# Full two-layer pre-norm GNN kernel in raw Bass: edge-softmax attention over sorted edges, then three SAGE layers, in barrier-separated phases

A Trainium2 kernel in raw Bass, reviewed for correctness before it was run.

## The reference

~~~python
import numpy as np
import jax
import jax.numpy as jnp
def _softmax(x, axis=-1):
    return jax.nn.softmax(x, axis=axis)
def _gelu(x):
    return jax.nn.gelu(x, approximate=True)
def _silu(x):
    return jax.nn.silu(x)
def _sigmoid(x):
    return jax.nn.sigmoid(x)
def _layernorm(x, axis=-1, eps=1e-05):
    m = jnp.mean(x, axis=axis, keepdims=True)
    v = jnp.var(x, axis=axis, keepdims=True)
    return (x - m) / jnp.sqrt(v + eps)
def _scatter_add(tgt, idx, src, axis=0):
    return tgt.at[idx].add(src)
def _segment_sum(src, seg, n):
    return jax.ops.segment_sum(src, seg, n)
kernel_name = 'mk_gnn_preln_d2_gnn_r8_53603a'
def setup_inputs(seed: int=0):
    np.random.seed(seed)
    _w = jnp.asarray
    def _rec_inputs():
        import jax
        import jax.numpy as jnp
        _gk = jax.random.key(seed)
        x = -0.0003713 + 1 * jax.random.normal(jax.random.fold_in(_gk, 1), (6250, 256), jnp.float32)
        src = jax.random.randint(jax.random.fold_in(_gk, 2), (100000,), 0, 6250, jnp.int32)
        dst = jax.random.randint(jax.random.fold_in(_gk, 3), (100000,), 0, 6250, jnp.int32)
        _o = jnp.argsort(dst, stable=True)
        src = src[_o]
        dst = dst[_o]
        edge_attr_16 = -0.00010739 + 0.99994 * jax.random.normal(jax.random.fold_in(_gk, 12), (100000, 16), jnp.float32)
        edge_attr_4 = jax.random.uniform(jax.random.fold_in(_gk, 13), (100000, 4), jnp.float32, 0.0, 1)
        return (x, src, dst, edge_attr_16, edge_attr_4)
    x, src, dst, edge_attr_16, edge_attr_4 = _rec_inputs()
    def _L0_gnn_setup():
        import jax, jax.numpy as jnp
        import numpy as np
        N = 6250
        E = 100000
        IN_DIM = 256
        H = 8
        D = 32
        T = 4
        F = 16
        NEG_SLOPE = 0.2
        key = jax.random.key(seed)
        ks = jax.random.split(key, 9)
        feat = jax.random.normal(ks[0], (N, IN_DIM), dtype=jnp.float32)
        e_pro = jax.random.normal(ks[1], (E, F), dtype=jnp.float32)
        mask = jax.random.uniform(ks[2], (E, T), dtype=jnp.float32)
        W_n = jax.random.normal(ks[3], (IN_DIM, H * D), dtype=jnp.float32) * (1.0 / np.sqrt(IN_DIM))
        attn_l = jax.random.normal(ks[4], (H, D, T), dtype=jnp.float32) * 0.1
        attn_r = jax.random.normal(ks[5], (H, D, T), dtype=jnp.float32) * 0.1
        attn_m = jax.random.normal(ks[6], (H, F, T), dtype=jnp.float32) * 0.1
        src = jax.random.randint(ks[7], (E,), 0, N, dtype=jnp.int32)
        dst = jax.random.randint(ks[8], (E,), 0, N, dtype=jnp.int32)
        return {'feat': feat, 'e_pro': e_pro, 'mask': mask, 'W_n': W_n, 'attn_l': attn_l, 'attn_r': attn_r, 'attn_m': attn_m, 'src': src, 'dst': dst}
    _L0_gnn_all = _L0_gnn_setup()
    _L0_gnn_in = {k: v for k, v in _L0_gnn_all.items() if k in ('W_n', 'attn_l', 'attn_r', 'attn_m')}
    del _L0_gnn_all
    def _L1_gnn_setup():
        import jax, jax.numpy as jnp
        import numpy as np
        N = 6250
        E = 37500
        D = 256
        EPS_NORM = 1e-12
        EPS_LN = 1e-05
        def sage_conv(x, src, dst, pW, pb, lW, lb, rW):
            msg = jax.nn.relu(x @ pW + pb)[src]
            agg = jax.ops.segment_sum(msg, dst, num_segments=N)
            deg = jax.ops.segment_sum(jnp.ones((src.shape[0],), msg.dtype), dst, num_segments=N)
            mean = agg / jnp.maximum(deg, 1.0)[:, None]
            out = mean @ lW + lb + x @ rW
            nrm = jnp.maximum(jnp.linalg.norm(out, axis=-1, keepdims=True), EPS_NORM)
            return out / nrm
        key = jax.random.key(seed)
        ks = jax.random.split(key, 20)
        s = np.float32(1.0 / np.sqrt(D))
        inp = {'x': jax.random.normal(ks[0], (N, D), jnp.float32), 'edge_index': jax.random.randint(ks[1], (2, E), 0, N, dtype=jnp.int64)}
        i = 2
        for l in range(3):
            inp[f'pW{l}'] = jax.random.normal(ks[i + 0], (D, D), jnp.float32) * s
            inp[f'pb{l}'] = jax.random.normal(ks[i + 1], (D,), jnp.float32) * s
            inp[f'lW{l}'] = jax.random.normal(ks[i + 2], (D, D), jnp.float32) * s
            inp[f'lb{l}'] = jax.random.normal(ks[i + 3], (D,), jnp.float32) * s
            inp[f'rW{l}'] = jax.random.normal(ks[i + 4], (D, D), jnp.float32) * s
            i += 5
        inp['ln_w'] = jnp.ones((D,), jnp.float32)
        inp['ln_b'] = jnp.zeros((D,), jnp.float32)
        return inp
    _L1_gnn_all = _L1_gnn_setup()
    _L1_gnn_in = {k: v for k, v in _L1_gnn_all.items() if k in ('pW0', 'pb0', 'lW0', 'lb0', 'rW0', 'pW1', 'pb1', 'lW1', 'lb1', 'rW1', 'pW2', 'pb2', 'lW2', 'lb2', 'rW2', 'ln_w', 'ln_b')}
    del _L1_gnn_all
    return {'x': x, 'src': src, 'dst': dst, 'edge_attr_16': edge_attr_16, 'edge_attr_4': edge_attr_4, 'L0_gnn_W_n': _L0_gnn_in['W_n'], 'L0_gnn_attn_l': _L0_gnn_in['attn_l'], 'L0_gnn_attn_r': _L0_gnn_in['attn_r'], 'L0_gnn_attn_m': _L0_gnn_in['attn_m'], 'L1_gnn_pW0': _L1_gnn_in['pW0'], 'L1_gnn_pb0': _L1_gnn_in['pb0'], 'L1_gnn_lW0': _L1_gnn_in['lW0'], 'L1_gnn_lb0': _L1_gnn_in['lb0'], 'L1_gnn_rW0': _L1_gnn_in['rW0'], 'L1_gnn_pW1': _L1_gnn_in['pW1'], 'L1_gnn_pb1': _L1_gnn_in['pb1'], 'L1_gnn_lW1': _L1_gnn_in['lW1'], 'L1_gnn_lb1': _L1_gnn_in['lb1'], 'L1_gnn_rW1': _L1_gnn_in['rW1'], 'L1_gnn_pW2': _L1_gnn_in['pW2'], 'L1_gnn_pb2': _L1_gnn_in['pb2'], 'L1_gnn_lW2': _L1_gnn_in['lW2'], 'L1_gnn_lb2': _L1_gnn_in['lb2'], 'L1_gnn_rW2': _L1_gnn_in['rW2'], 'L1_gnn_ln_w': _L1_gnn_in['ln_w'], 'L1_gnn_ln_b': _L1_gnn_in['ln_b']}
def reference(x, src, dst, edge_attr_16, edge_attr_4, L0_gnn_W_n, L0_gnn_attn_l, L0_gnn_attn_r, L0_gnn_attn_m, L1_gnn_pW0, L1_gnn_pb0, L1_gnn_lW0, L1_gnn_lb0, L1_gnn_rW0, L1_gnn_pW1, L1_gnn_pb1, L1_gnn_lW1, L1_gnn_lb1, L1_gnn_rW1, L1_gnn_pW2, L1_gnn_pb2, L1_gnn_lW2, L1_gnn_lb2, L1_gnn_rW2, L1_gnn_ln_w, L1_gnn_ln_b):
    import jax
    import jax.numpy as jnp
    def _L0_gnn_ref(feat, e_pro, mask, W_n, attn_l, attn_r, attn_m, src, dst):
        import jax, jax.numpy as jnp
        import numpy as np
        N = 6250
        E = 100000
        IN_DIM = 256
        H = 8
        D = 32
        T = 4
        F = 16
        NEG_SLOPE = 0.2
        feat_src = (feat @ W_n).reshape(N, H, D)
        el = jnp.einsum('nhd,hdt->nht', feat_src, attn_l)
        er = jnp.einsum('nhd,hdt->nht', feat_src, attn_r)
        em = jnp.einsum('ef,hft->eht', e_pro, attn_m)
        left = jnp.einsum('eht,et->eh', el[src], mask)
        right = jnp.einsum('eht,et->eh', er[dst], mask)
        em_e = jnp.einsum('eht,et->eh', em, mask)
        e = (left + right + em_e) / 3.0
        e = jnp.where(e > 0, e, NEG_SLOPE * e)
        e_max = jax.ops.segment_max(e, dst, num_segments=N)
        e_exp = jnp.exp(e - e_max[dst])
        e_sum = jax.ops.segment_sum(e_exp, dst, num_segments=N)
        a = e_exp / e_sum[dst]
        msg = feat_src[src] * a[:, :, None]
        rst = jax.ops.segment_sum(msg, dst, num_segments=N)
        return rst.reshape(N, H * D)
    def _L1_gnn_ref(x, edge_index, pW0, pb0, lW0, lb0, rW0, pW1, pb1, lW1, lb1, rW1, pW2, pb2, lW2, lb2, rW2, ln_w, ln_b):
        import jax, jax.numpy as jnp
        import numpy as np
        N = 6250
        E = 37500
        D = 256
        EPS_NORM = 1e-12
        EPS_LN = 1e-05
        def sage_conv(x, src, dst, pW, pb, lW, lb, rW):
            msg = jax.nn.relu(x @ pW + pb)[src]
            agg = jax.ops.segment_sum(msg, dst, num_segments=N)
            deg = jax.ops.segment_sum(jnp.ones((src.shape[0],), msg.dtype), dst, num_segments=N)
            mean = agg / jnp.maximum(deg, 1.0)[:, None]
            out = mean @ lW + lb + x @ rW
            nrm = jnp.maximum(jnp.linalg.norm(out, axis=-1, keepdims=True), EPS_NORM)
            return out / nrm
        src, dst = (edge_index[0], edge_index[1])
        h = jax.nn.silu(sage_conv(x, src, dst, pW0, pb0, lW0, lb0, rW0))
        h = jax.nn.silu(sage_conv(h, src, dst, pW1, pb1, lW1, lb1, rW1))
        h = sage_conv(h, src, dst, pW2, pb2, lW2, lb2, rW2)
        mu = jnp.mean(h, axis=-1, keepdims=True)
        var = jnp.mean(jnp.square(h - mu), axis=-1, keepdims=True)
        return (h - mu) * jax.lax.rsqrt(var + EPS_LN) * ln_w + ln_b
    edge_index = jnp.stack([src, dst])
    h = jnp.maximum(_layernorm(x, axis=-1), 0.0)
    x = x + _L0_gnn_ref(h, edge_attr_16, edge_attr_4, L0_gnn_W_n, L0_gnn_attn_l, L0_gnn_attn_r, L0_gnn_attn_m, src, dst)
    h = jnp.maximum(_layernorm(x, axis=-1), 0.0)
    x = x + _L1_gnn_ref(h, edge_index, L1_gnn_pW0, L1_gnn_pb0, L1_gnn_lW0, L1_gnn_lb0, L1_gnn_rW0, L1_gnn_pW1, L1_gnn_pb1, L1_gnn_lW1, L1_gnn_lb1, L1_gnn_rW1, L1_gnn_pW2, L1_gnn_pb2, L1_gnn_lW2, L1_gnn_lb2, L1_gnn_rW2, L1_gnn_ln_w, L1_gnn_ln_b)
    return x
_drawn_inputs = setup_inputs
def setup_inputs(seed=0):
    import zlib
    import numpy as np
    out = dict(_drawn_inputs(seed))
    spreads = {'L1_gnn_ln_w': (1.0, 0.2), 'L1_gnn_ln_b': (0.0, 0.1)}
    factors = {'edge_attr_16': 4.733,
     'edge_attr_4': 5.395,
     'L0_gnn_attn_l': 5.309,
     'L0_gnn_attn_r': 7.568,
     'L0_gnn_attn_m': 4.495,
     'L1_gnn_pb0': 8.0,
     'L1_gnn_lb0': 4.752}
    for name, (base, spread) in spreads.items():
        noise = np.random.default_rng([zlib.crc32(name.encode()), seed]).standard_normal(out[name].shape)
        drawn = base * np.exp(spread * noise) if base else spread * noise
        out[name] = jnp.asarray(drawn.astype(out[name].dtype))
    for name, factor in factors.items():
        out[name] = (out[name] * factor).astype(out[name].dtype)
    return out
~~~

## The kernel

A first version; none has passed the check yet.

The kernel computes both residual GNN layers on one core. Edges are sorted by destination and walked in 98 chunks of 1024. Source rows are gathered by indirect DMA, and each chunk is summed into its 128-node blocks by a one-hot matmul, with a running maximum per node to keep the softmax stable. The node side goes in seven groups of seven blocks: layer norm or L2 norm, transposes, projections, and message tables kept in DRAM. Each phase has its own semaphores, cleared behind a barrier, and large SBUF regions are shared between phases.

~~~python
import numpy as np
import concourse.bass as bass
from concourse import mybir
from contextlib import ExitStack
fp32 = mybir.dt.float32
int32 = mybir.dt.int32
ALU = mybir.AluOpType
ACT = mybir.ActivationFunctionType
AX = mybir.AxisListType
P = 128
N, E, D = 6250, 100000, 256
HEADS, HD, KINDS, FEATS = 8, 32, 4, 16
LAYERS = 3
BLOCKS = -(-N // P)
TILES = 8
CHUNK = TILES * P
CHUNKS = -(-E // CHUNK)
SLOTS = 2
ROUNDS = CHUNKS // SLOTS
assert CHUNKS == ROUNDS * SLOTS
PAIRS = CHUNKS + BLOCKS - 1
GROUP = 7
GROUPS = BLOCKS // GROUP
assert BLOCKS == GROUP * GROUPS
HW = HD + 1
WIDE = HEADS * HW
ROW = WIDE + HEADS * KINDS
MAXC, LASTC, ONEC = WIDE, WIDE + HEADS, WIDE + HEADS + 1
SUMC = ONEC + 1
FAR = 1.0e30
LN_EPS = 1e-5
NORM_EPS = 1e-12
SLOPE = 0.2
class Mem:
    pass
def phase(nc, name, sems):
    stack = ExitStack()
    made = {s: nc.alloc_semaphore(f"{name}_{s}") for s in sems.split()}
    def clear():
        nc.clear_and_free_semaphores(list(made.values()))
        nc.all_engine_barrier()
    stack.callback(clear)
    block = stack.enter_context(nc.Block())
    return stack, block, made
def hold(eng, sem, value):
    eng.wait_ge(sem, value)
    eng.nop(nofuse=True)
def group_rows(ap):
    return ap.rearrange("(g j p) d -> g p j d", p=P, j=GROUP)
def setup(nc, m, a):
    stack, block, s = phase(nc, "setup", "zeroed iota loaded tr_w wt_done fold done_v dv")
    with stack:
        @block.gpsimd
        def _(pool):
            nc.gpsimd.iota(m.iota_row[:], [[1, P]], base=0, channel_multiplier=0,
                           allow_small_or_imprecise_dtypes=True)
            nc.gpsimd.iota(m.iota_blk[:], [[P, BLOCKS]], base=0, channel_multiplier=1,
                           allow_small_or_imprecise_dtypes=True)
            nc.gpsimd.iota(m.blk0[:], [[P, BLOCKS]], base=0, channel_multiplier=0,
                           allow_small_or_imprecise_dtypes=True)
            nc.gpsimd.iota(m.ident[:], [[1, P]], base=0, channel_multiplier=-1,
                           allow_small_or_imprecise_dtypes=True).then_inc(s["iota"], 1)
        @block.sync
        def _(sp):
            sp.dma_start(m.w_node[:, :, 0:D], a["L0_gnn_W_n"].rearrange("(k p) n -> p k n", p=P)).then_inc(s["loaded"], 16)
            sp.dma_start(m.attn_edge[:], a["L0_gnn_attn_m"].rearrange("h f t -> f h t")).then_inc(s["loaded"], 16)
            for l in range(LAYERS):
                for half, w in ((0, f"L1_gnn_pW{l}"), (1, f"L1_gnn_rW{l}")):
                    sp.dma_start(m.w_pr[:, l, :, half * D:(half + 1) * D],
                                 a[w].rearrange("(k p) n -> p k n", p=P)).then_inc(s["loaded"], 16)
                for half, w in ((0, f"L1_gnn_pb{l}"), (1, f"L1_gnn_lb{l}")):
                    sp.dma_start(m.bias[:, l, half * D:(half + 1) * D],
                                 a[w][None, :].to_broadcast([P, D])).then_inc(s["loaded"], 16)
                sp.dma_start(m.w_l[:, l], a[f"L1_gnn_lW{l}"].rearrange("(k p) n -> p k n", p=P)).then_inc(s["loaded"], 16)
            sp.dma_start(m.ln_w[:], a["L1_gnn_ln_w"][None, :].to_broadcast([P, D])).then_inc(s["loaded"], 16)
            sp.dma_start(m.ln_b[:], a["L1_gnn_ln_b"][None, :].to_broadcast([P, D])).then_inc(s["loaded"], 16)
        @block.scalar
        def _(act):
            act.dma_start(m.src[:], a["src"]).then_inc(s["loaded"], 16)
            act.dma_start(m.dst[:], a["dst"]).then_inc(s["loaded"], 16)
            act.dma_start(m.nxt[:], a["dst_next"]).then_inc(s["loaded"], 16)
            act.dma_start(m.ends[:], a["chunk_ends"]).then_inc(s["loaded"], 16)
            act.wait_ge(s["zeroed"], 1)
            for side, w in ((0, "L0_gnn_attn_l"), (1, "L0_gnn_attn_r")):
                for h in range(HEADS):
                    at = (h % 4) * HD
                    col = side * HEADS * KINDS + h * KINDS
                    act.dma_start(m.attn_diag[at:at + HD, h // 4, col:col + KINDS], a[w][h]).then_inc(s["loaded"], 16)
        loads = 16 * (2 + 5 * LAYERS + 2 + 4 + 2 * HEADS)
        @block.vector
        def _(dve):
            nc.vector.memset(m.attn_diag[:], 0.0).then_inc(s["zeroed"], 1)
            nc.vector.memset(m.eps_ln[:], LN_EPS)
            nc.vector.memset(m.flags[:], -FAR)
            nc.vector.memset(m.acc[:], 0.0)
            nc.vector.memset(m.node_max[:], -FAR)
            nc.vector.memset(m.degree[:], 0.0)
            nc.vector.memset(m.pairs_of[:], 0).then_inc(s["dv"], 1)
            dve.wait_ge(s["iota"], 1)
            nc.vector.tensor_scalar(m.ident[:], m.ident[:], 0.0, None, ALU.is_equal).then_inc(s["dv"], 1)
            dve.wait_ge(s["loaded"], loads)
            dve.wait_ge(s["dv"], 2)
            nc.vector.tensor_copy(m.dst_f[:], m.dst[:]).then_inc(s["dv"], 1)
            nc.vector.tensor_tensor(m.last[:], m.dst[:], m.nxt[:], ALU.not_equal)
            nc.vector.tensor_scalar(m.pairs_of[0:1, 1:CHUNKS + 1], m.ends[:], 7, None, ALU.logical_shift_right)
            dve.wait_ge(s["tr_w"], 1)
            for j in range(2):
                last = nc.vector.tensor_copy(m.w_nodeT[:, j, :], m.ps[:, j, 0:D])
            last.then_inc(s["wt_done"], 1)
            dve.wait_ge(s["fold"], 1)
            nc.vector.tensor_copy(m.w_node[:, :, D:D + 2 * HEADS * KINDS], m.ps[:, 2:4, 0:2 * HEADS * KINDS]).then_inc(s["done_v"], 1)
            dve.wait_ge(s["done_v"], 1)
        @block.tensor
        def _(pe):
            pe.wait_ge(s["loaded"], loads)
            pe.wait_ge(s["dv"], 2)
            for k in range(2):
                for j in range(2):
                    last = nc.tensor.transpose(m.ps[:, j, k * P:(k + 1) * P],
                                               m.w_node[:, k, j * P:(j + 1) * P], m.ident[:])
            last.then_inc(s["tr_w"], 1)
            pe.wait_ge(s["wt_done"], 1)
            for k in range(2):
                for j in range(2):
                    last = nc.tensor.matmul(m.ps[:, 2 + k, 0:2 * HEADS * KINDS], m.w_nodeT[:, j, k * P:(k + 1) * P],
                                            m.attn_diag[:, j, :], start=(j == 0), stop=(j == 1))
            last.then_inc(s["fold"], 1)
def run_flags(nc, m, a):
    stack, block, s = phase(nc, "flags", "loaded sub flag stored")
    with stack:
        @block.sync
        def _(sp):
            sp.dma_start(m.lin_a[:], a["dst_line"]).then_inc(s["loaded"], 16)
            sp.dma_start(m.lin_b[:], a["dst_line_next"]).then_inc(s["loaded"], 16)
            sp.wait_ge(s["flag"], 1)
            sp.dma_start(m.flag_dram.rearrange("(p n) -> p n", p=P), m.lin_f[:]).then_inc(s["stored"], 16)
            sp.wait_ge(s["stored"], 16)
        @block.vector
        def _(dve):
            dve.wait_ge(s["loaded"], 32)
            nc.vector.tensor_tensor(m.lin_f[:], m.lin_a[:], m.lin_b[:], ALU.not_equal).then_inc(s["sub"], 1)
            dve.wait_ge(s["sub"], 1)
            nc.vector.tensor_scalar(m.lin_f[:], m.lin_f[:], -FAR, None, ALU.mult).then_inc(s["flag"], 1)
def ln_vector(nc, dve, m, s, x, i):
    for j in range(GROUP):
        last = nc.vector.bn_stats(m.bn[:, j, :], x[:, j, :])
    last.then_inc(s["ln_stats"], 1)
    hold(dve, s["ln_stats"], i + 1)
    for j in range(GROUP):
        last = nc.vector.bn_aggr(m.mv[:, j, :], m.bn[:, j, :])
    last.then_inc(s["ln_mv"], 1)
    dve.wait_ge(s["ln_sqrt"], i + 1)
    nc.vector.reciprocal(m.rstd[:], m.std[:]).then_inc(s["ln_rstd"], 1)
    dve.wait_ge(s["ln_rstd"], i + 1)
    nc.vector.scalar_tensor_tensor(m.shift[:], m.mv[:, :, 0], -1.0, m.rstd[:], ALU.mult, ALU.mult).then_inc(s["ln_shift"], 1)
def ln_scalar_sqrt(nc, act, m, s, i):
    act.wait_ge(s["ln_mv"], i + 1)
    nc.scalar.activation(m.std[:], m.mv[:, :, 1], ACT.Sqrt, bias=m.eps_ln[:, 0:1]).then_inc(s["ln_sqrt"], 1)
def ln_scalar_apply(nc, act, m, s, x, out, func, i):
    act.wait_ge(s["ln_shift"], i + 1)
    for j in range(GROUP):
        last = nc.scalar.activation(out[:, j, :], x[:, j, :], func, bias=m.shift[:, j:j + 1], scale=m.rstd[:, j:j + 1])
    last.then_inc(s["h"], 1)
def transpose_group(nc, m, rows):
    for j in range(GROUP):
        for k in range(2):
            at = j * 2 + k
            last = nc.tensor.transpose(m.ps[:, at // 4, (at % 4) * P:(at % 4 + 1) * P],
                                       rows[:, j, k * P:(k + 1) * P], m.ident[:])
    return last
def copy_transposed(nc, m):
    return nc.scalar.activation(m.hT[:].rearrange("p j k n -> p (j k n)"),
                                m.ps[:, 0:4, :].rearrange("p b n -> p (b n)")[:, 0:GROUP * D], ACT.Copy)
def node_features(nc, m, a):
    stack, block, s = phase(nc, "nodes", "x0 ln_stats ln_mv ln_sqrt ln_rstd ln_shift h trans ht mm evac stored zero")
    x_g = group_rows(a["x"])
    table = group_rows(m.table0)
    with stack:
        @block.sync
        def _(sp):
            with sp.Fori(0, GROUPS) as g:
                sp.wait_ge(s["h"], g)
                sp.dma_start(m.x_in[:], x_g[bass.ds(g, 1)].rearrange("o p j d -> (o p) j d")).then_inc(s["x0"], 16)
        @block.vector
        def _(dve):
            nc.vector.memset(m.table_rows[:], 0.0).then_inc(s["zero"], 1)
            dve.wait_ge(s["zero"], 1)
            with dve.Fori(0, GROUPS) as g:
                dve.wait_ge(s["x0"], 16 * g + 16)
                ln_vector(nc, dve, m, s, m.x_in, g)
                dve.wait_ge(s["stored"], 16 * g)
                for j in range(GROUP):
                    dve.wait_ge(s["mm"], g * GROUP + j + 1)
                    out = m.ps[:, 4 + j % 4, :]
                    nc.vector.tensor_copy(m.table_rows[:, j, 0:WIDE].rearrange("p (h c) -> p h c", c=HW)[:, :, 0:HD],
                                          out[:, 0:D].rearrange("p (h c) -> p h c", c=HD))
                    nc.vector.tensor_copy(m.table_rows[:, j, WIDE:ROW], out[:, D:D + 32])
                    nc.vector.tensor_copy(m.right[:, bass.ds(g * GROUP + j, 1), :].rearrange("p o c -> p (o c)"),
                                          out[:, D + 32:D + 64]).then_inc(s["evac"], 1)
        @block.scalar
        def _(act):
            with act.Fori(0, GROUPS) as g:
                ln_scalar_sqrt(nc, act, m, s, g)
                act.wait_ge(s["trans"], g)
                ln_scalar_apply(nc, act, m, s, m.x_in, m.h, ACT.Relu, g)
                act.wait_ge(s["trans"], g + 1)
                act.wait_ge(s["mm"], g * GROUP)
                copy_transposed(nc, m).then_inc(s["ht"], 1)
                act.wait_ge(s["evac"], (g + 1) * GROUP)
                act.dma_start(table[bass.ds(g, 1)].rearrange("o p j d -> (o p) j d"), m.table_rows[:]).then_inc(s["stored"], 16)
            act.wait_ge(s["stored"], 16 * GROUPS)
        @block.tensor
        def _(pe):
            with pe.Fori(0, GROUPS) as g:
                pe.wait_ge(s["h"], g + 1)
                pe.wait_ge(s["ht"], g)
                transpose_group(nc, m, m.h).then_inc(s["trans"], 1)
                pe.wait_ge(s["ht"], g + 1)
                for j in range(GROUP):
                    if j >= 4:
                        pe.wait_ge(s["evac"], g * GROUP + j - 3)
                    else:
                        pe.wait_ge(s["evac"], g * GROUP)
                    for k in range(2):
                        last = nc.tensor.matmul(m.ps[:, 4 + j % 4, 0:D + 64], m.hT[:, j, k, :], m.w_node[:, k, :],
                                                start=(k == 0), stop=(k == 1))
                    last.then_inc(s["mm"], 1)
def chunk_blocks(nc, eng, m, c):
    lo = eng.value_load(m.pairs_of[0:1, bass.ds(c, 1)], min_val=0, max_val=BLOCKS - 1)
    hi = eng.value_load(m.pairs_of[0:1, bass.ds(c + 1, 1)], min_val=0, max_val=BLOCKS - 1)
    return lo, hi
def gather_chunks(nc, pool, m, s, rows, table, used):
    with pool.Fori(0, ROUNDS) as i:
        for k in range(SLOTS):
            pool.wait_ge(s[used], used_before(i, k))
            nc.gpsimd.tensor_copy(m.index[:, k, :], m.src[:, bass.ds((i * SLOTS + k) * TILES, TILES)]).then_inc(s["index"], 1)
            hold(pool, s["index"], i * SLOTS + k + 1)
            for t in range(TILES):
                pool.indirect_dma_start(rows[k][t], None, table,
                                        bass.IndirectOffsetOnAxis(ap=m.index[:, k, t:t + 1], axis=0)).then_inc(s[f"rows{k}"], 16)
def used_before(i, k):
    return i * SLOTS + k + 1 - SLOTS if k == SLOTS - 1 else i * SLOTS
def attention_edges(nc, m, a):
    stack, block, s = phase(nc, "attend", "rows0 rows1 index edges0 edges1 edge_mm oht right_mm tmp masked red third leaky "
                            "xt fwd bwd mt diff expd maxes local onehot agg tmx cm nmax dif2 expm scaled part added chunk_sum dl")
    rows = [[m.ring[:, k, t, 0:ROW] for t in range(TILES)] for k in range(SLOTS)]
    mask_c = a["edge_attr_4"]
    feat_c = a["edge_attr_16"]
    with stack:
        @block.gpsimd
        def _(pool):
            gather_chunks(nc, pool, m, s, rows, m.table0, "chunk_sum")
        @block.sync
        def _(sp):
            with sp.Fori(0, ROUNDS) as i:
                for k in range(SLOTS):
                    c = i * SLOTS + k
                    sp.wait_ge(s["chunk_sum"], used_before(i, k))
                    sp.dma_start(m.e_featT[:, k, :], feat_c[bass.ds(c, 1)].rearrange("o f e -> (o f) e")).then_inc(s[f"edges{k}"], 16)
                    sp.dma_start(m.e_mask[:, k, :], mask_c[bass.ds(c, 1)].rearrange("o p n -> (o p) n")).then_inc(s[f"edges{k}"], 16)
                    sp.dma_start(m.dst_bc[:, k, :], a["dst_edges"][bass.ds(c, 1)].to_broadcast([P, CHUNK])).then_inc(s[f"edges{k}"], 16)
                    sp.dma_start(m.flags[:, k, 1:CHUNK],
                                 m.flag_rows[bass.ds(c, 1), 0:CHUNK - 1].to_broadcast([HEADS, CHUNK - 1])).then_inc(s[f"edges{k}"], 16)
        @block.tensor
        def _(pe):
            with pe.Fori(0, ROUNDS) as i:
                for k in range(SLOTS):
                    c = i * SLOTS + k
                    lo, hi = chunk_blocks(nc, pe, m, c)
                    pe.wait_ge(s[f"edges{k}"], 64 * i + 64)
                    pe.wait_ge(s["tmp"], c)
                    for t in range(TILES):
                        last = nc.tensor.matmul(m.ps[:, 0, t * 32:(t + 1) * 32], m.e_featT[:, k, t * P:(t + 1) * P],
                                                m.attn_edge[:].rearrange("f h t -> f (h t)"), start=(t == 0), stop=(t == TILES - 1))
                    last.then_inc(s["edge_mm"], 1)
                    with pe.Fori(lo, hi + 1) as b:
                        pe.wait_ge(s["oht"], c + b + 1)
                        for t in range(TILES):
                            last = nc.tensor.matmul(m.ps[:, 0, t * 32:(t + 1) * 32], m.one_hotT[:, t * P:(t + 1) * P],
                                                    m.right[:, bass.ds(b, 1), :].rearrange("p o c -> p (o c)"),
                                                    start=False, stop=True, skip_group_check=True)
                        last.then_inc(s["right_mm"], 1)
                    pe.wait_ge(s["leaky"], c + 1)
                    pe.wait_ge(s["bwd"], c)
                    for t in range(TILES):
                        last = nc.tensor.transpose(m.ps[0:HEADS, 1 + t // 4, (t % 4) * P:(t % 4 + 1) * P],
                                                   m.score[:, t, :], m.ident[:])
                    last.then_inc(s["xt"], 1)
                    pe.wait_ge(s["bwd"], c + 1)
                    hold(pe, s["maxes"], c)
                    for t in range(TILES):
                        last = nc.tensor.transpose(m.ps[:, 3, t * HEADS:(t + 1) * HEADS],
                                                   m.seg_max[:, t * P:(t + 1) * P], m.ident[0:HEADS, 0:HEADS])
                    last.then_inc(s["mt"], 1)
                    hold(pe, s["local"], c + 1)
                    with pe.Fori(lo, hi + 1) as b:
                        pe.wait_ge(s["onehot"], c + b + 1)
                        pe.wait_ge(s["added"], c + b)
                        for t in range(TILES):
                            last = nc.tensor.matmul(m.ps[:, 4, 0:SUMC], m.one_hot[:, t, :], m.ring[:, k, t, 0:SUMC],
                                                    start=(t == 0), stop=(t == TILES - 1))
                        last.then_inc(s["agg"], 1)
        @block.vector
        def _(dve):
            with dve.Fori(0, ROUNDS) as i:
                for k in range(SLOTS):
                    c = i * SLOTS + k
                    lo, hi = chunk_blocks(nc, dve, m, c)
                    hold(dve, s[f"edges{k}"], 64 * i + 64)
                    with dve.Fori(lo, hi + 1) as b:
                        dve.wait_ge(s["right_mm"], c + b)
                        nc.vector.tensor_scalar(m.one_hotT[:], m.dst_bc[:, k, :], m.iota_blk[:, bass.ds(b, 1)], None,
                                                ALU.is_equal).then_inc(s["oht"], 1)
                    dve.wait_ge(s["right_mm"], c + hi + 1)
                    dve.wait_ge(s[f"rows{k}"], 16 * TILES * (i + 1))
                    nc.vector.tensor_tensor(m.kinds[:], m.ps[:, 0, 0:TILES * 32].rearrange("p (t c) -> p t c", c=32),
                                            m.ring[:, k, :, WIDE:ROW], ALU.add).then_inc(s["tmp"], 1)
                    dve.wait_ge(s["tmp"], c + 1)
                    kinds4 = m.kinds[:].rearrange("p t (h n) -> p t h n", n=KINDS)
                    mask4 = m.e_mask[:, k, :].rearrange("p (t n) -> p t n", n=KINDS)[:, :, None, :].to_broadcast([P, TILES, HEADS, KINDS])
                    nc.vector.tensor_tensor(kinds4, kinds4, mask4, ALU.mult).then_inc(s["masked"], 1)
                    dve.wait_ge(s["masked"], c + 1)
                    nc.vector.tensor_reduce(m.score0[:], kinds4, AX.X, ALU.add).then_inc(s["red"], 1)
                    dve.wait_ge(s["red"], c + 1)
                    nc.vector.tensor_scalar(m.score0[:], m.score0[:], 1.0 / 3.0, None, ALU.mult).then_inc(s["third"], 1)
                    dve.wait_ge(s["third"], c + 1)
                    nc.vector.scalar_tensor_tensor(m.score[:], m.score0[:], SLOPE, m.score0[:], ALU.mult, ALU.max).then_inc(s["leaky"], 1)
                    dve.wait_ge(s["xt"], c + 1)
                    nc.vector.tensor_tensor_scan(m.run_max[:], m.flags[:, k, 0:CHUNK],
                                                 m.ps[0:HEADS, 1:3, :].rearrange("p b n -> p (b n)"), 0.0, ALU.add, ALU.max).then_inc(s["fwd"], 1)
                    dve.wait_ge(s["fwd"], c + 1)
                    dve.wait_ge(s["mt"], c)
                    nc.vector.tensor_tensor_scan(m.seg_max[:, ::-1], m.flags[:, k, 1:CHUNK + 1][:, ::-1], m.run_max[:, ::-1],
                                                 0.0, ALU.add, ALU.max).then_inc(s["bwd"], 1)
                    dve.wait_ge(s["mt"], c + 1)
                    maxes = m.ps[:, 3, 0:TILES * HEADS].rearrange("p (t h) -> p t h", h=HEADS)
                    nc.vector.tensor_tensor(m.diff[:], m.score[:], maxes, ALU.subtract).then_inc(s["diff"], 1)
                    lastc = m.last[:, bass.ds(c * TILES, TILES)]
                    nc.vector.tensor_tensor(m.ring[:, k, :, MAXC:LASTC], maxes, lastc[:, :, None].to_broadcast([P, TILES, HEADS]),
                                            ALU.mult).then_inc(s["maxes"], 1)
                    nc.vector.tensor_copy(m.ring[:, k, :, LASTC:LASTC + 1], lastc[:, :, None])
                    nc.vector.memset(m.ring[:, k, :, ONEC:ONEC + 1], 1.0)
                    dve.wait_ge(s["expd"], c + 1)
                    heads = m.ring[:, k, :, 0:WIDE].rearrange("p t (h c) -> p t h c", c=HW)
                    nc.vector.tensor_tensor(heads[:, :, :, 0:HD], heads[:, :, :, 0:HD],
                                            heads[:, :, :, HD:HW].to_broadcast([P, TILES, HEADS, HD]), ALU.mult).then_inc(s["local"], 1)
                    with dve.Fori(lo, hi + 1) as b:
                        q = c + b
                        blk = bass.ds(b, 1)
                        dve.wait_ge(s["agg"], q)
                        nc.vector.tensor_scalar(m.dst_loc[:], m.dst_f[:, bass.ds(c * TILES, TILES)], m.blk0[:, blk], None,
                                                ALU.subtract).then_inc(s["dl"], 1)
                        dve.wait_ge(s["dl"], q + 1)
                        nc.vector.tensor_tensor(m.one_hot[:], m.iota_row[:, None, :].to_broadcast([P, TILES, P]),
                                                m.dst_loc[:, :, None].to_broadcast([P, TILES, P]), ALU.is_equal).then_inc(s["onehot"], 1)
                        dve.wait_ge(s["agg"], q + 1)
                        nc.vector.tensor_scalar(m.absent[:], m.ps[:, 4, LASTC:LASTC + 1], FAR, -FAR, ALU.mult, ALU.add).then_inc(s["tmx"], 1)
                        dve.wait_ge(s["tmx"], q + 1)
                        nc.vector.tensor_scalar(m.chunk_max[:], m.ps[:, 4, MAXC:LASTC], m.absent[:, 0:1], None, ALU.add).then_inc(s["cm"], 1)
                        dve.wait_ge(s["cm"], q + 1)
                        nmax = m.node_max[:, blk, :].rearrange("p o h -> p (o h)")
                        nc.vector.tensor_tensor(m.new_max[:], nmax, m.chunk_max[:], ALU.max).then_inc(s["nmax"], 1)
                        dve.wait_ge(s["nmax"], q + 1)
                        nc.vector.tensor_tensor(m.fall[:, 0, :], nmax, m.new_max[:], ALU.subtract)
                        nc.vector.tensor_tensor(m.fall[:, 1, :], m.chunk_max[:], m.new_max[:], ALU.subtract).then_inc(s["dif2"], 1)
                        hold(dve, s["expm"], q + 1)
                        nc.vector.tensor_copy(nmax, m.new_max[:])
                        acc = m.acc[:, blk, :].rearrange("p o (h c) -> p (o h) c", c=HW)
                        nc.vector.tensor_tensor(acc, acc, m.factor[:, 0, :, None].to_broadcast([P, HEADS, HW]), ALU.mult).then_inc(s["scaled"], 1)
                        nc.vector.tensor_tensor(m.part[:], m.ps[:, 4, 0:WIDE].rearrange("p (h c) -> p h c", c=HW),
                                                m.factor[:, 1, :, None].to_broadcast([P, HEADS, HW]), ALU.mult).then_inc(s["part"], 1)
                        dve.wait_ge(s["part"], q + 1)
                        dve.wait_ge(s["scaled"], q + 1)
                        nc.vector.tensor_tensor(m.degree[:, blk], m.degree[:, blk], m.ps[:, 4, ONEC:SUMC], ALU.add)
                        nc.vector.tensor_tensor(acc, acc, m.part[:], ALU.add).then_inc(s["added"], 1)
                        hold(dve, s["added"], q + 1)
                    nc.vector.memset(m.absent[:], 0.0).then_inc(s["chunk_sum"], 1)
                    hold(dve, s["chunk_sum"], c + 1)
        @block.scalar
        def _(act):
            with act.Fori(0, ROUNDS) as i:
                for k in range(SLOTS):
                    c = i * SLOTS + k
                    lo, hi = chunk_blocks(nc, act, m, c)
                    act.wait_ge(s["diff"], c + 1)
                    heads = m.ring[:, k, :, 0:WIDE].rearrange("p t (h c) -> p t h c", c=HW)
                    nc.scalar.activation(heads[:, :, :, HD], m.diff[:], ACT.Exp).then_inc(s["expd"], 1)
                    with act.Fori(lo, hi + 1) as b:
                        act.wait_ge(s["dif2"], c + b + 1)
                        act.wait_ge(s["added"], c + b)
                        nc.scalar.activation(m.factor[:], m.fall[:], ACT.Exp).then_inc(s["expm"], 1)
def project_scalar(nc, act, m, s, l, g, msg):
    act.wait_ge(s["trans"], g + 1)
    act.wait_ge(s["mm"], g * GROUP)
    copy_transposed(nc, m).then_inc(s["ht"], 1)
    act.wait_ge(s["evac"], (g + 1) * GROUP)
    nc.scalar.activation(m.msg[:], m.msg[:], ACT.Relu).then_inc(s["relu"], 1)
    act.wait_ge(s["relu"], g + 1)
    act.dma_start(msg[bass.ds(g, 1)].rearrange("o p j d -> (o p) j d"), m.msg[:]).then_inc(s["stored"], 16)
def project_tensor(nc, pe, m, s, l, g):
    pe.wait_ge(s["h"], g + 1)
    transpose_group(nc, m, m.h).then_inc(s["trans"], 1)
    pe.wait_ge(s["ht"], g + 1)
    for j in range(GROUP):
        pe.wait_ge(s["evac"], g * GROUP + (j - 3 if j >= 4 else 0))
        for k in range(2):
            last = nc.tensor.matmul(m.ps[:, 4 + j % 4, :], m.hT[:, j, k, :], m.w_pr[:, l, k, :], start=(k == 0), stop=(k == 1))
        last.then_inc(s["mm"], 1)
def project_vector(nc, dve, m, s, l, g):
    dve.wait_ge(s["stored"], 16 * g)
    for j in range(GROUP):
        dve.wait_ge(s["mm"], g * GROUP + j + 1)
        nc.vector.tensor_tensor(m.msg[:, j, :], m.ps[:, 4 + j % 4, 0:D], m.bias[:, l, 0:D], ALU.add)
        nc.vector.tensor_tensor(m.root[:, bass.ds(g * GROUP + j, 1), :].rearrange("p o c -> p (o c)"),
                                m.ps[:, 4 + j % 4, D:2 * D], m.bias[:, l, D:2 * D], ALU.add).then_inc(s["evac"], 1)
def attention_nodes(nc, m, a):
    stack, block, s = phase(nc, "resid", "x0 sum recip norm x1 ln_stats ln_mv ln_sqrt ln_rstd ln_shift h trans ht mm evac relu stored kept deg")
    x_g = group_rows(a["x"])
    x1_g = group_rows(m.x1)
    with stack:
        @block.sync
        def _(sp):
            with sp.Fori(0, GROUPS) as g:
                sp.wait_ge(s["kept"], 16 * g)
                sp.wait_ge(s["h"], g)
                sp.dma_start(m.x_in[:], x_g[bass.ds(g, 1)].rearrange("o p j d -> (o p) j d")).then_inc(s["x0"], 16)
                sp.wait_ge(s["x1"], g + 1)
                sp.dma_start(x1_g[bass.ds(g, 1)].rearrange("o p j d -> (o p) j d"), m.x_in[:]).then_inc(s["kept"], 16)
            sp.wait_ge(s["kept"], 16 * GROUPS)
        @block.vector
        def _(dve):
            nc.vector.tensor_scalar(m.degree[:], m.degree[:], 1.0, None, ALU.max).then_inc(s["deg"], 1)
            dve.wait_ge(s["deg"], 1)
            nc.vector.reciprocal(m.inv_deg[:], m.degree[:])
            with dve.Fori(0, GROUPS) as g:
                heads = m.acc[:, bass.ds(g * GROUP, GROUP), :].rearrange("p j (h c) -> p (j h) c", c=HW)
                nc.vector.tensor_scalar(m.weight[:], heads[:, :, HD], 1.0e-30, None, ALU.max).then_inc(s["sum"], 1)
                dve.wait_ge(s["sum"], g + 1)
                nc.vector.reciprocal(m.weight[:], m.weight[:]).then_inc(s["recip"], 1)
                dve.wait_ge(s["recip"], g + 1)
                nc.vector.tensor_tensor(m.o[:].rearrange("p j (h c) -> p (j h) c", c=HD), heads[:, :, 0:HD],
                                        m.weight[:, :, None].to_broadcast([P, GROUP * HEADS, HD]), ALU.mult).then_inc(s["norm"], 1)
                dve.wait_ge(s["norm"], g + 1)
                dve.wait_ge(s["x0"], 16 * g + 16)
                nc.vector.tensor_tensor(m.x_in[:], m.x_in[:], m.o[:], ALU.add).then_inc(s["x1"], 1)
                dve.wait_ge(s["x1"], g + 1)
                ln_vector(nc, dve, m, s, m.x_in, g)
                project_vector(nc, dve, m, s, 0, g)
        @block.scalar
        def _(act):
            with act.Fori(0, GROUPS) as g:
                ln_scalar_sqrt(nc, act, m, s, g)
                ln_scalar_apply(nc, act, m, s, m.x_in, m.h, ACT.Relu, g)
                project_scalar(nc, act, m, s, 0, g, group_rows(m.tables[0]))
            act.wait_ge(s["stored"], 16 * GROUPS)
        @block.tensor
        def _(pe):
            with pe.Fori(0, GROUPS) as g:
                project_tensor(nc, pe, m, s, 0, g)
def sum_edges(nc, m, l):
    stack, block, s = phase(nc, f"edges{l}", "rows0 rows1 index dl onehot agg added chunk_sum zero")
    rows = [[m.ring[:, k, t, 0:D] for t in range(TILES)] for k in range(SLOTS)]
    with stack:
        @block.gpsimd
        def _(pool):
            gather_chunks(nc, pool, m, s, rows, m.tables[l], "chunk_sum")
        @block.tensor
        def _(pe):
            with pe.Fori(0, ROUNDS) as i:
                for k in range(SLOTS):
                    c = i * SLOTS + k
                    lo, hi = chunk_blocks(nc, pe, m, c)
                    hold(pe, s[f"rows{k}"], 16 * TILES * (i + 1))
                    with pe.Fori(lo, hi + 1) as b:
                        pe.wait_ge(s["onehot"], c + b + 1)
                        pe.wait_ge(s["added"], c + b)
                        for t in range(TILES):
                            last = nc.tensor.matmul(m.ps[:, 4, 0:D], m.one_hot[:, t, :], m.ring[:, k, t, 0:D],
                                                    start=(t == 0), stop=(t == TILES - 1))
                        last.then_inc(s["agg"], 1)
        @block.vector
        def _(dve):
            nc.vector.memset(m.agg[:], 0.0).then_inc(s["zero"], 1)
            dve.wait_ge(s["zero"], 1)
            with dve.Fori(0, ROUNDS) as i:
                for k in range(SLOTS):
                    c = i * SLOTS + k
                    lo, hi = chunk_blocks(nc, dve, m, c)
                    with dve.Fori(lo, hi + 1) as b:
                        q = c + b
                        dve.wait_ge(s["agg"], q)
                        nc.vector.tensor_scalar(m.dst_loc[:], m.dst_f[:, bass.ds(c * TILES, TILES)], m.blk0[:, bass.ds(b, 1)], None,
                                                ALU.subtract).then_inc(s["dl"], 1)
                        dve.wait_ge(s["dl"], q + 1)
                        nc.vector.tensor_tensor(m.one_hot[:], m.iota_row[:, None, :].to_broadcast([P, TILES, P]),
                                                m.dst_loc[:, :, None].to_broadcast([P, TILES, P]), ALU.is_equal).then_inc(s["onehot"], 1)
                        dve.wait_ge(s["agg"], q + 1)
                        acc = m.agg[:, bass.ds(b, 1), :].rearrange("p o c -> p (o c)")
                        nc.vector.tensor_tensor(acc, acc, m.ps[:, 4, 0:D], ALU.add).then_inc(s["added"], 1)
                        hold(dve, s["added"], q + 1)
                    nc.vector.memset(m.absent[:], 0.0).then_inc(s["chunk_sum"], 1)
                    hold(dve, s["chunk_sum"], c + 1)
def layer_nodes(nc, m, a, l):
    final = l == LAYERS - 1
    stack, block, s = phase(nc, f"nodes{l}", "scaled mtrans mht lmm o sq ss nsqrt floor nrecip y h stored "
                            + ("x0 out ln_stats ln_mv ln_sqrt ln_rstd ln_shift aff affb" if final
                               else "ey e1 er trans ht mm evac relu"))
    x1_g = group_rows(m.x1)
    out_g = group_rows(a["out"])
    with stack:
        if final:
            @block.sync
            def _(sp):
                with sp.Fori(0, GROUPS) as g:
                    sp.wait_ge(s["stored"], 16 * g)
                    sp.dma_start(m.x_in[:], x1_g[bass.ds(g, 1)].rearrange("o p j d -> (o p) j d")).then_inc(s["x0"], 16)
                    sp.wait_ge(s["out"], g + 1)
                    sp.dma_start(out_g[bass.ds(g, 1)].rearrange("o p j d -> (o p) j d"), m.x_in[:]).then_inc(s["stored"], 16)
                sp.wait_ge(s["stored"], 16 * GROUPS)
        @block.vector
        def _(dve):
            with dve.Fori(0, GROUPS) as g:
                agg = m.agg[:, bass.ds(g * GROUP, GROUP), :]
                nc.vector.tensor_tensor(m.mean[:], agg, m.inv_deg[:, bass.ds(g * GROUP, GROUP)][:, :, None].to_broadcast([P, GROUP, D]),
                                        ALU.mult).then_inc(s["scaled"], 1)
                for j in range(GROUP):
                    dve.wait_ge(s["lmm"], g * GROUP + j + 1)
                    nc.vector.tensor_tensor(m.o[:, j, :], m.ps[:, 4 + j % 4, 0:D],
                                            m.root[:, bass.ds(g * GROUP + j, 1), :].rearrange("p o c -> p (o c)"), ALU.add).then_inc(s["o"], 1)
                dve.wait_ge(s["o"], (g + 1) * GROUP)
                nc.vector.tensor_tensor(m.h[:], m.o[:], m.o[:], ALU.mult).then_inc(s["sq"], 1)
                dve.wait_ge(s["sq"], g + 1)
                nc.vector.tensor_reduce(m.norm2[:], m.h[:], AX.X, ALU.add).then_inc(s["ss"], 1)
                dve.wait_ge(s["nsqrt"], g + 1)
                nc.vector.tensor_scalar(m.norm[:], m.norm[:], NORM_EPS, None, ALU.max).then_inc(s["floor"], 1)
                dve.wait_ge(s["floor"], g + 1)
                nc.vector.reciprocal(m.inv_norm[:], m.norm[:]).then_inc(s["nrecip"], 1)
                dve.wait_ge(s["nrecip"], g + 1)
                nc.vector.tensor_tensor(m.o[:], m.o[:], m.inv_norm[:, :, None].to_broadcast([P, GROUP, D]), ALU.mult).then_inc(s["y"], 1)
                if not final:
                    dve.wait_ge(s["ey"], g + 1)
                    nc.vector.tensor_scalar(m.mean[:], m.mean[:], 1.0, None, ALU.add).then_inc(s["e1"], 1)
                    dve.wait_ge(s["e1"], g + 1)
                    nc.vector.reciprocal(m.mean[:], m.mean[:]).then_inc(s["er"], 1)
                    dve.wait_ge(s["er"], g + 1)
                    nc.vector.tensor_tensor(m.h[:], m.o[:], m.mean[:], ALU.mult).then_inc(s["h"], 1)
                    project_vector(nc, dve, m, s, l + 1, g)
                else:
                    dve.wait_ge(s["y"], g + 1)
                    ln_vector(nc, dve, m, s, m.o, g)
                    dve.wait_ge(s["h"], g + 1)
                    nc.vector.tensor_tensor(m.h[:], m.h[:], m.ln_w[:, None, :].to_broadcast([P, GROUP, D]), ALU.mult).then_inc(s["aff"], 1)
                    dve.wait_ge(s["aff"], g + 1)
                    nc.vector.tensor_tensor(m.h[:], m.h[:], m.ln_b[:, None, :].to_broadcast([P, GROUP, D]), ALU.add).then_inc(s["affb"], 1)
                    dve.wait_ge(s["affb"], g + 1)
                    dve.wait_ge(s["x0"], 16 * g + 16)
                    nc.vector.tensor_tensor(m.x_in[:], m.x_in[:], m.h[:], ALU.add).then_inc(s["out"], 1)
        @block.scalar
        def _(act):
            with act.Fori(0, GROUPS) as g:
                act.wait_ge(s["mtrans"], g + 1)
                copy_transposed(nc, m).then_inc(s["mht"], 1)
                act.wait_ge(s["ss"], g + 1)
                nc.scalar.activation(m.norm[:], m.norm2[:], ACT.Sqrt).then_inc(s["nsqrt"], 1)
                if not final:
                    act.wait_ge(s["y"], g + 1)
                    nc.scalar.activation(m.mean[:], m.o[:], ACT.Exp, scale=-1.0).then_inc(s["ey"], 1)
                    project_scalar(nc, act, m, s, l + 1, g, group_rows(m.tables[l + 1]))
                else:
                    ln_scalar_sqrt(nc, act, m, s, g)
                    ln_scalar_apply(nc, act, m, s, m.o, m.h, ACT.Identity, g)
            if not final:
                act.wait_ge(s["stored"], 16 * GROUPS)
        @block.tensor
        def _(pe):
            with pe.Fori(0, GROUPS) as g:
                pe.wait_ge(s["scaled"], g + 1)
                if not final:
                    pe.wait_ge(s["ht"], g)
                pe.wait_ge(s["mht"], g)
                transpose_group(nc, m, m.mean).then_inc(s["mtrans"], 1)
                pe.wait_ge(s["mht"], g + 1)
                if not final:
                    pe.wait_ge(s["evac"], g * GROUP)
                for j in range(GROUP):
                    pe.wait_ge(s["o"], g * GROUP + (j - 3 if j >= 4 else 0))
                    for k in range(2):
                        last = nc.tensor.matmul(m.ps[:, 4 + j % 4, 0:D], m.hT[:, j, k, :], m.w_l[:, l, k, :], start=(k == 0), stop=(k == 1))
                    last.then_inc(s["lmm"], 1)
                if not final:
                    pe.wait_ge(s["o"], (g + 1) * GROUP)
                    project_tensor(nc, pe, m, s, l + 1, g)
def build(nc, a):
    m = Mem()
    m.table0 = nc.dram_tensor("attention_table", (BLOCKS * P, ROW), fp32, kind="Internal").ap()
    m.tables = [nc.dram_tensor(f"message_table{l}", (BLOCKS * P, D), fp32, kind="Internal").ap() for l in range(LAYERS)]
    m.x1 = nc.dram_tensor("x_after_attention", (BLOCKS * P, D), fp32, kind="Internal").ap()
    m.flag_dram = nc.dram_tensor("run_flags", (CHUNKS * CHUNK,), fp32, kind="Internal").ap()
    m.flag_rows = m.flag_dram.rearrange("(c n) -> c n", n=CHUNK)
    with ExitStack() as ctx:
        def sb(name, shape, dt=fp32):
            return ctx.enter_context(nc.sbuf_tensor(name, shape, dt))
        m.iota_row = sb("iota_row", [P, P])
        m.iota_blk = sb("iota_blk", [P, BLOCKS])
        m.blk0 = sb("blk0", [P, BLOCKS])
        m.ident = sb("ident", [P, P])
        m.eps_ln = sb("eps_ln", [P, 1])
        m.w_node = sb("w_node", [P, 2, D + 64])
        m.attn_diag = sb("attn_diag", [P, 2, 64])
        m.attn_edge = sb("attn_edge", [FEATS, HEADS, KINDS])
        m.w_pr = sb("w_pr", [P, LAYERS, 2, 2 * D])
        m.w_l = sb("w_l", [P, LAYERS, 2, D])
        m.bias = sb("bias", [P, LAYERS, 2 * D])
        m.ln_w = sb("ln_w", [P, D])
        m.ln_b = sb("ln_b", [P, D])
        m.src = sb("src_index", [P, CHUNKS * TILES], int32)
        m.dst_f = sb("dst_f", [P, CHUNKS * TILES])
        m.last = sb("last_of_node", [P, CHUNKS * TILES])
        m.ends = sb("chunk_end_dst", [1, CHUNKS], int32)
        m.pairs_of = sb("pairs_of", [1, CHUNKS + 1], int32)
        m.degree = sb("degree", [P, BLOCKS])
        m.inv_deg = sb("inv_deg", [P, BLOCKS])
        m.node_max = sb("node_max", [P, BLOCKS, HEADS])
        m.right = sb("right_scores", [P, BLOCKS, HEADS * KINDS])
        m.acc = sb("acc", [P, BLOCKS, WIDE])
        m.agg = m.acc[:].rearrange("p b c -> p (b c)")[:, 0:BLOCKS * D].rearrange("p (b c) -> p b c", c=D)
        shared = sb("shared", [P, BLOCKS * D])
        m.root = shared[:].rearrange("p (b c) -> p b c", c=D)
        at = [0]
        def part(cols, dt=fp32):
            view = shared[:, at[0]:at[0] + cols]
            at[0] += cols
            assert at[0] <= BLOCKS * D
            return view if dt is fp32 else view.bitcast(dt)
        m.one_hotT = part(CHUNK)
        m.dst_bc = part(SLOTS * CHUNK, int32).rearrange("p (k e) -> p k e", k=SLOTS)
        m.e_featT = part(SLOTS * CHUNK)[0:FEATS].rearrange("p (k e) -> p k e", k=SLOTS)
        m.run_max = part(CHUNK)[0:HEADS]
        m.seg_max = part(CHUNK)[0:HEADS]
        m.flags = part(SLOTS * (CHUNK + 1))[0:HEADS].rearrange("p (k e) -> p k e", k=SLOTS)
        m.e_mask = part(SLOTS * TILES * KINDS).rearrange("p (k e) -> p k e", k=SLOTS)
        m.kinds = part(TILES * 32).rearrange("p (t c) -> p t c", t=TILES)
        m.score0 = part(TILES * HEADS).rearrange("p (t c) -> p t c", t=TILES)
        m.score = part(TILES * HEADS).rearrange("p (t c) -> p t c", t=TILES)
        m.diff = part(TILES * HEADS).rearrange("p (t c) -> p t c", t=TILES)
        m.part = part(WIDE).rearrange("p (h c) -> p h c", c=HW)
        m.absent = sb("absent", [P, 1])
        m.chunk_max = sb("chunk_max", [P, HEADS])
        m.new_max = sb("new_max", [P, HEADS])
        m.fall = sb("fall", [P, 2, HEADS])
        m.factor = sb("factor", [P, 2, HEADS])
        m.index = sb("index", [P, SLOTS, TILES], int32)
        m.dst_loc = sb("dst_loc", [P, TILES])
        m.one_hot = sb("one_hot", [P, TILES, P])
        ring = sb("ring", [P, SLOTS * TILES * ROW + GROUP * D * 2])
        m.ring = ring[:, 0:SLOTS * TILES * ROW].rearrange("p (k t c) -> p k t c", k=SLOTS, t=TILES)
        m.table_rows = ring[:, 0:GROUP * ROW].rearrange("p (j c) -> p j c", c=ROW)
        flat = [ring[:, n * GROUP * D:(n + 1) * GROUP * D] for n in range(4)]
        m.msg = flat[0].rearrange("p (j c) -> p j c", c=D)
        m.o = flat[1].rearrange("p (j c) -> p j c", c=D)
        m.mean = flat[2].rearrange("p (j c) -> p j c", c=D)
        m.hT = ring[:, 3 * GROUP * D:4 * GROUP * D].rearrange("p (j k n) -> p j k n", j=GROUP, k=2)
        m.w_nodeT = ring[:, 0:2 * D].rearrange("p (j n) -> p j n", j=2)
        m.dst = ring[:, 512:512 + CHUNKS * TILES].bitcast(int32)
        m.nxt = ring[:, 1296:1296 + CHUNKS * TILES].bitcast(int32)
        m.lin_a, m.lin_b = m.dst, m.nxt
        m.lin_f = ring[:, 2080:2080 + CHUNKS * TILES]
        m.x_in = sb("x_in", [P, GROUP, D])
        m.h = sb("h", [P, GROUP, D])
        m.bn = sb("bn", [P, GROUP, 6])
        m.mv = sb("mv", [P, GROUP, 2])
        m.std = sb("std", [P, GROUP])
        m.rstd = sb("rstd", [P, GROUP])
        m.shift = sb("shift", [P, GROUP])
        m.norm2 = sb("norm2", [P, GROUP])
        m.norm = sb("norm", [P, GROUP])
        m.inv_norm = sb("inv_norm", [P, GROUP])
        m.weight = sb("weight", [P, GROUP * HEADS])
        m.ps = ctx.enter_context(nc.psum_tensor("ps", [P, 8, 512], fp32))
        setup(nc, m, a)
        run_flags(nc, m, a)
        node_features(nc, m, a)
        attention_edges(nc, m, a)
        attention_nodes(nc, m, a)
        for l in range(LAYERS):
            sum_edges(nc, m, l)
            layer_nodes(nc, m, a, l)
def kernel(**inputs):
    import concourse.bacc as _bacc
    from concourse import mybir as _mybir
    from concourse.bass_utils import run_bass_kernel_spmd as _run
    rows = CHUNKS * CHUNK
    def padded(x, n, fill):
        x = np.asarray(x)
        out = np.full((n,) + x.shape[1:], fill, x.dtype)
        out[:x.shape[0]] = x
        return out
    arrays = {}
    for name, value in inputs.items():
        value = np.asarray(value)
        if name == "x":
            arrays[name] = padded(value, BLOCKS * P, 0)
        elif name == "src":
            arrays[name] = padded(value, rows, 0).reshape(-1, P).T
        elif name == "dst":
            line = padded(value, rows, BLOCKS * P - 1)
            after = np.concatenate([line[1:], line[:1]])
            arrays["dst_line"] = line.reshape(P, -1)
            arrays["dst_line_next"] = after.reshape(P, -1)
            arrays["dst_edges"] = line.reshape(CHUNKS, CHUNK)
            arrays["chunk_ends"] = line[CHUNK - 1::CHUNK].reshape(1, CHUNKS)
            after = after.copy()
            after[CHUNK - 1::CHUNK] = -1
            arrays["dst"] = line.reshape(-1, P).T
            arrays["dst_next"] = after.reshape(-1, P).T
        elif name == "edge_attr_16":
            arrays[name] = padded(value, rows, 0).reshape(CHUNKS, CHUNK, FEATS).transpose(0, 2, 1)
        elif name == "edge_attr_4":
            arrays[name] = padded(value, rows, 0).reshape(CHUNKS, TILES, P, KINDS).transpose(0, 2, 1, 3).reshape(CHUNKS, P, TILES * KINDS)
        else:
            arrays[name] = value
    arrays = {f"in_{k}": np.ascontiguousarray(v) for k, v in arrays.items()}
    nc = _bacc.Bacc("TRN2", target_bir_lowering=False, num_devices=1)
    a = {k[3:]: nc.dram_tensor(k, v.shape, _mybir.dt.from_np(v.dtype), kind="ExternalInput").ap() for k, v in arrays.items()}
    a["out"] = nc.dram_tensor("out", (BLOCKS * P, D), _mybir.dt.float32, kind="ExternalOutput").ap()
    build(nc, a)
    r = _run(nc, [arrays], core_ids=[0])
    return r.results[0]["out"][:N]
~~~

## The check

The check is the build for the chip, then a run in the instruction-level simulator with its race detector on. The run must end, and the outputs must be finite and agree with the reference within bounds. The ways it can end:

A. it passes
B. a data race: two accesses to the same memory (SBUF, PSUM or DRAM) that nothing orders, a PSUM bank conflict among them
C. a semaphore race: a wait that different increments can meet, or an increment or clear that is not ordered with a wait and can change what the wait sees
D. deadlock or hang: instructions wait on each other for ever, whether the build finds the cycle, the simulator stops, or the run times out
E. NaN or inf turns up in an output or on the way
F. wrong values: finite, but they differ from the reference by more than the check allows
G. a read of memory that was never written or still holds another tile's data, or an access out of bounds
H. the build refuses the kernel: no space, an operand or instruction that the hardware rules do not allow, or a check of the builder such as low-precision accumulation
I. the chip stops the program with an error

## The review, before the run

**Pair counting.** `pairs_of[0]` is 0 and `pairs_of[c+1]` is the block of the last destination in chunk c. Chunk c therefore starts in the block where chunk c-1 ended. The pairs before block b of chunk c number exactly `c + b`, and the total is 97+48+1 = 146. The waits on `oht`, `right_mm`, `onehot`, `agg`, `added` and `expm` all use this number, and each loop trip increments once.

**DMA semaphores.** Setup issues 19 loads on SP and 20 on ACT. `loads` is 16*(2+15+2+4+16) = 624 = 39*16. `edges{k}` gets four DMAs a round against `64 * i + 64`. `rows{k}` gets eight against `16 * TILES * (i + 1)`. The next round for a slot waits on `chunk_sum`, which the vector engine raises after the last `agg`, so no wait can be met by a later transfer. `used_before` gives 2i for both slots, which is safe for each. The last value of every DMA semaphore is awaited before its phase ends.

**PSUM, attention.**
- Bank 0 is rewritten after `tmp` reaches c.
- Banks 1–2 are rewritten after `bwd`, and bank 3 after `maxes`.
- Bank 4 is rewritten after `added` reaches c+b, which follows the reads of the sums, maxima and degree.
- In bank 0 only t==0 has `start`. The Trainium skill's PSUM page says that clears the written bits of the whole bank, so t=1..7 overwrite. The later `start=False` matmuls then add the right-hand scores. Only that second group carries `skip_group_check`; the first relies on the group being the bank.

**PSUM, node phases.** Transposes use banks 0–3, guarded by `ht`/`mht`. Products use banks 4–7. Tile j≥4 waits for count g*7+j-3, exactly the evacuation of tile j-4. In `layer_nodes` the two matmul sets share banks, separated by `o` reaching (g+1)*7 and `evac` reaching g*7.

**Same-engine dependences.** Each read after write on the vector engine has a wait, among them `dl`, `tmx`, `cm`, `nmax`, `part`, `scaled`, `added`, `sq`, `floor`, `e1`, `er`, `aff`. `ln_stats` is held before `bn_aggr`. `factor` is protected by `added`, and `fall` by `expm`.

**Reused memory.** `shared` parts end at 9994 of 12544 columns. `flags` keeps its -FAR end cells from setup because nothing writes `shared` before attention. `root` takes it over afterwards. In `ring`, `table_rows` (0–2072) and `hT` (5376–7168) do not meet. `msg`, `o` and `mean` are disjoint. The `agg` view of `acc` is zeroed after attention has consumed `acc`.

**Space.** The SBUF tensors sum to about 51,050 words, 204 KB a partition. The SBUF skill page leaves about 208 KiB (213 KB), so it fits with little spare.

**Numerics.** The forward scan resets at `flags[0]`, and the backward scan at `flags[1024]`. One `last` edge per run and chunk makes the matmul of `MAXC` return the maximum itself. A present node gets 1e30-1e30 = 0; an absent one gets -1e30 and exp gives 0. Never-seen nodes have exp(0) on zero data. Empty nodes divide by 1e-30 and give 0. Padding edges go to node 6271, which is cut off.

**Layouts.** `hT`, the folded `w_node`, the mask and the transposed scores agree with edge index t*128+p and node index block*128+p. Vector access patterns have at most three free dimensions, and no vector instruction takes two PSUM tensors.

**Progress.** One trip of each phase was followed through all engines. Every wait has its producer earlier in the chain, and first-trip thresholds are zero where they must be.

**Least trust.** Builder acceptance in `attention_edges` is the weakest place: the reversed views `m.seg_max[:, ::-1]`, pointer scalars at register offsets such as `m.iota_blk[:, bass.ds(b, 1)]`, and `value_load` at a dynamic column on the tensor, vector and scalar engines. These are operand-form questions; no ordering fault was found.

A 0.55, B 0.09, C 0.04, D 0.06, E 0.02, F 0.07, G 0.03, H 0.13, I 0.01

Forecast: A.

## The result

The version passed the check.

## Why

The run ended with finite outputs inside the bounds and with no report from the race detector. No run with a part left out is shown, so the reasons below come from the code, and every slip named is not run.

**The pair counter.** The inner loops wait on `c + b`. That is right only if each chunk starts in the block where the chunk before it ended. `lo` and `hi` come from neighbouring cells of `pairs_of`; cell 0 is zero and the others are `m.ends` shifted right by 7. Chunk c then has hi-lo+1 trips, and the total is 97+48+1 = 146. Starting `lo` at the chunk's own first destination would drop a trip wherever a chunk border falls on a block border. Later waits would then ask for more than had been counted.

**One marked edge per run and chunk.** `after[CHUNK - 1::CHUNK] = -1` makes `m.last` true on the last edge of every chunk, even if its run goes on into the next one. The matmul column `LASTC` is then exactly 1 or 0 per node. `absent` becomes exactly 0 or -1e30, because 1e30-1e30 cancels. Without that line, a run cut by a chunk border would count as absent in its first chunk. Its running maximum would stay at -1e30, so the next chunk's rescaling factor for `acc`, exp of about -1e30, would be 0, and that share would be lost.

**The scans.** The DMA fills cells 1 to 1023 of `flags`. Cells 0 and 1024 keep -1e30 from the memset in `setup`, since no phase in between writes `shared`. The resets at both chunk ends rest on those two cells.

**Bank 0.** The edge product opens the bank with `start=(t == 0)`, and the one-hot product adds with `start=False`. The vector engine reads after `right_mm` reaches `c + hi + 1`. The tensor engine reopens the bank only after `pe.wait_ge(s["tmp"], c)`. A `start=True` on the second product would clear the bank's written bits and drop the edge term.

**Bank 4.** The pair's last read in program order is `m.degree`, just before the add that raises `added`. The next pair's matmul waits for `added` at c+b. Raising `added` before that read would take this guard away and leave the wait for `onehot`, which the vector engine raises later in its queue.

**Ring columns used twice.** `MAXC`, `LASTC` and `ONEC` lie on the gathered left scores, columns 264 to 295. Those scores are read by the add that raises `tmp`, and the overwrite comes later on the same engine, after waits through `mt`. The slot is refilled only after `wait_ge(s[used], used_before(i, k))`, which is 2i for both slots. Slot 1 needs exactly that, and slot 0 needs one less.

**Phases over shared memory.** `root` over the attention scratch, `agg` over `acc`, and `lin_a`, `lin_b` over the setup part of `ring` depend on the separation of the phases, for which `clear` has a barrier. Every DMA semaphore is awaited to its last value inside its own phase.

**Node groups.** Seven tiles share four banks. `j - 3` is the count that frees the bank of tile j-4. With `j - 4`, the matmul could overwrite a bank still being read.

The evidence does not settle how much margin each guard has, nor how near the error is to the bounds.

## On a chip

The pass does not show how the chip's `Exp` and `Sqrt` agree with the simulator's; the Trainium skill's ScalarE page gives a measured error for exp of up to 165 ULP, and here the factors from `Exp` are multiplied into `acc` once per pair. The code opens each accumulation group with a start matmul, so stale PSUM state should not matter. Running time on a chip is open: nothing shown measures it.

## The review in hindsight

The forecast was right. The deciding step was the pair count: "The pairs before block b of chunk c number exactly `c + b`, and the total is 97+48+1 = 146." That settles the attention thresholds built from the pair count at once. The bank-by-bank pass and the sum of about 51,050 words closed the next risks.

The place of least trust, the operand forms in `attention_edges`, was stated as a question for the builder and not as a fault. The run shows that the builder accepted the reversed views, the pointer scalars at register offsets and the `value_load` calls.

Three places were thinner than the verdict needed. "One `last` edge per run and chunk" was stated without the line that makes it true, `after[CHUNK - 1::CHUNK] = -1`. The `MAXC` to `ONEC` columns lie on the gathered left scores, and the review does not say what orders that overwrite. "One trip of each phase was followed" gives no steps. All three hold when checked in the code.

## What to carry to other kernels

When a semaphore threshold is built from two loop variables, prove the formula over all trips, including a chunk border that falls on a block border. When columns or banks serve two purposes inside one trip, find the last reader of the first purpose on each engine and check that the count releasing the second is raised by that reader, or, for a compute reader, by a later compute instruction or drain of its engine, or behind a wait on one of these. Where a one-hot matmul carries a maximum or a flag, check that exactly one row is marked for each node present in a chunk, at cut runs as well. When phases share memory, check that each DMA semaphore reaches its last value under a wait before the phase's barrier.
